# A change to a kernel

A Trainium2 kernel in raw Bass for eight cores. Each change is traced through the code before it is run; then its result is given, and at the end why.

## The inputs

From the reference program:

~~~python
kernel_name = 'mk_seq_postln_d1_jaxref_r4_d6ad85'
_drawn_inputs = setup_inputs
def setup_inputs(seed: int=0):
    np.random.seed(seed)
    _w = jnp.asarray
    def _L0_attn_setup():
        import jax, jax.numpy as jnp
        import numpy as np
        B, S, D = (8, 512, 256)
        key = jax.random.key(seed)
        kx, kw, kb = jax.random.split(key, 3)
        x = jax.random.normal(kx, (B, S, D), dtype=jnp.float32)
        W = jax.random.normal(kw, (3 * D, D), dtype=jnp.float32) * (1.0 / np.sqrt(D))
        b = jax.random.normal(kb, (3 * D,), dtype=jnp.float32) * 0.01
        return {'x': x, 'W': W, 'b': b}
    _L0_attn_in = _L0_attn_setup()
    def _L0_ffn_setup():
        import jax, jax.numpy as jnp
        import numpy as np
        EMB = 256
        FF = 4 * EMB
        def _ternary(w):
            scale = jnp.maximum(jnp.mean(jnp.abs(w)), 1e-08)
            w_t = jnp.clip(jnp.round(w / scale), -1.0, 1.0)
            return w + jax.lax.stop_gradient(w_t - w)
        key = jax.random.key(seed)
        kx, k1, k2, kb1, kb2 = jax.random.split(key, 5)
        x = jax.random.normal(kx, (4, 512, EMB), dtype=jnp.float32)
        lim1 = 1.0 / np.sqrt(EMB)
        lim2 = 1.0 / np.sqrt(FF)
        W1 = jax.random.uniform(k1, (FF, EMB), jnp.float32, -lim1, lim1)
        b1 = jax.random.uniform(kb1, (FF,), jnp.float32, -lim1, lim1)
        W2 = jax.random.uniform(k2, (EMB, FF), jnp.float32, -lim2, lim2)
        b2 = jax.random.uniform(kb2, (EMB,), jnp.float32, -lim2, lim2)
        return {'x': x, 'W1': W1, 'b1': b1, 'W2': W2, 'b2': b2}
    _L0_ffn_in = _L0_ffn_setup()
    _d = {'L0_attn_x': _L0_attn_in['x'], 'L0_attn_W': _L0_attn_in['W'], 'L0_attn_b': _L0_attn_in['b'], 'L0_ffn_W1': _L0_ffn_in['W1'], 'L0_ffn_b1': _L0_ffn_in['b1'], 'L0_ffn_W2': _L0_ffn_in['W2'], 'L0_ffn_b2': _L0_ffn_in['b2']}
    _x0 = _d['L0_attn_x']
    _d['L0_attn_x'] = jax.random.normal(jax.random.fold_in(jax.random.key(seed), 1), (8, 1024, 256), dtype=_x0.dtype)
    del _x0
    return _d
def setup_inputs(seed=0):
    import zlib
    import numpy as np
    out = dict(_drawn_inputs(seed))
    spreads = {}
    factors = {'L0_attn_b': 4.936, 'L0_ffn_b1': 23.028, 'L0_ffn_b2': 64.0}
    for name, (base, spread) in spreads.items():
        noise = np.random.default_rng([zlib.crc32(name.encode()), seed]).standard_normal(out[name].shape)
        drawn = base * np.exp(spread * noise) if base else spread * noise
        out[name] = jnp.asarray(drawn.astype(out[name].dtype))
    for name, factor in factors.items():
        out[name] = (out[name] * factor).astype(out[name].dtype)
    return out
~~~

## The kernel

This version passes the check below. Parts that the changes do not touch are left out, as marked.

~~~python
from contextlib import ExitStack
import concourse.bass as bass
from concourse import mybir
ALU = mybir.AluOpType
ACT = mybir.ActivationFunctionType
F32 = mybir.dt.float32
F32R = mybir.dt.float32r
AX_X = mybir.AxisListType.X
CORES = 8
P = 128
HALF = 512
LN_EPS = 1e-5
MIN_SCALE = 1e-8
W1, W2 = 0, 1
def postln_block_kernel(nc, x, x_t, w_qk, w_v, cols, rows, w1_t, w2_t, out):
    S, D = x.shape
    DC = D // P
    TILES = S // P
    NH = S // HALF
    TPH = HALF // P
    FF = w1_t.shape[2]
    FC = FF // P
    U = NH * FC
    DV = D + 2
    SCALE = 1.0 / D
    L = 2 * TILES
    assert D & (D - 1) == 0 and NH == 2 and DC == 2 and TILES == 8 and FC == 8
    PIECES = [(0, HALF // 2), (HALF // 2, HALF), (HALF, S)]
    def pieces_for(last_column):
        return len([a for a, _ in PIECES if a < last_column])
    with ExitStack() as ctx:
        def sb(name, shape, dt=F32):
            return ctx.enter_context(nc.sbuf_tensor(name, shape, dt))
        def sem(name):
            return ctx.enter_context(nc.semaphore(name))
        ones = sb("ones", [P, P])
        neg_half, eps, zero = sb("neg_half", [P, 1]), sb("eps", [P, 1]), sb("zero", [P, 1])
        gelu_of_zero = sb("gelu_of_zero", [P, 1])
        column = sb("column", [P, FC + P])
        b1_col, identity = column[:, 0:FC], column[:, FC:]
        b2_row = sb("b2_row", [P, D])
        bqk = sb("bqk", [P, DC])
        g_bias, v_bias = sb("g_bias", [P, DC]), sb("v_bias", [P, DV])
        m_hi, m_lo = sb("m_hi", [P, DC, D], F32R), sb("m_lo", [P, DC, D], F32R)
        wv_hi, wv_lo = sb("wv_hi", [P, DC, DV], F32R), sb("wv_lo", [P, DC, DV], F32R)
        w1 = sb("w1", [P, DC, FF], F32R)
        w2 = sb("w2", [P, FC, D], F32R)
        tern = [w1[:].rearrange("p a b -> p (a b)"), w2[:].rearrange("p a b -> p (a b)")]
        PARTS = 4
        PART = D * FF // P // PARTS
        abs_part, part_sum = sb("abs_part", [P, 2, PARTS]), sb("part_sum", [P, 2, 2])
        scale, cut = sb("scale", [P, 2]), sb("cut", [P, 2])
        CONSTS = 6
        xt_hi, xt_lo = sb("xt_hi", [P, DC, S], F32R), sb("xt_lo", [P, DC, S], F32R)
        g_hi, g_lo = sb("g_hi", [P, DC, S], F32R), sb("g_lo", [P, DC, S], F32R)
        v_scaled, v_hl = sb("v_scaled", [P, D]), sb("v_hl", [P, TILES, 2, D], F32R)
        p_f = sb("p_f", [P, 2, S])
        p_hi, p_lo = sb("p_hi", [P, TILES, S], F32R), sb("p_lo", [P, TILES, S], F32R)
        x1 = sb("x1", [P, TILES, D])
        s_max, s_bias = sb("s_max", [P, TILES]), sb("s_bias", [P, TILES])
        p_sum, p_rsum = sb("p_sum", [P, TILES]), sb("p_rsum", [P, TILES])
        stats, mean_var = sb("stats", [P, L, 6]), sb("mean_var", [P, L, 2])
        var_eps, neg_mean = sb("var_eps", [P, L]), sb("neg_mean", [P, L])
        rstd, shift = sb("rstd", [P, L]), sb("shift", [P, L])
        xt_raw = p_f[:].rearrange("p h (c n) -> p h c n", c=DC)
        h_f = p_f[:].rearrange("p a (c n) -> p (a c) n", n=HALF)
        RH = 4
        with ExitStack() as early:
            def sb_early(name, shape):
                return early.enter_context(nc.sbuf_tensor(name, shape, F32))
            abs_w = sb_early("abs_w", [P, 2, D * FF // P])
            wqk = sb_early("wqk", [P, DC, 2 * D + 2])
            wv_raw = sb_early("wv_raw", [P, DC, D])
            tern_raw = sb_early("tern_raw", [P, 2, D * FF // P])
            v_f = sb_early("v_f", [P, TILES, DV])
        wq, bq_bk, wk = wqk[:, :, 0:D], wqk[:, :, D:D + 2], wqk[:, :, D + 2:]
# ... lines 77 to 79 left out
        def second_half_in(p_part):
            return p_part[:].rearrange("p a (b n) -> p (a b) n", n=HALF)[:, 0:FC, :]
        h_hi, h_lo = [h0_hi[:], second_half_in(p_hi)], [h0_lo[:], second_half_in(p_lo)]
        psum = ctx.enter_context(nc.psum_tensor("psum", [P, 8, HALF], F32))
        SCORE_PAIRS = 3
        def ps_scores(j):
            return psum[:, 2 * (j % SCORE_PAIRS):2 * (j % SCORE_PAIRS) + 2, :]
        ps_m = psum[:, 0:DC, 0:D + 2]
        ps_bias = psum[:, 2, 0:2 * DC].rearrange("p (c z) -> p c z", z=2)
        ps_g = [psum[:, bank, :] for bank in (4, 5, 7, 6)]
        ps_v = [psum[:, bank, 0:DV] for bank in (6, 7, 2, 7, 6, 7, 6, 7)]
        ps_sums = psum[:, 6, 0:2]
        ACC = [7, 4, 6, 5, 7, 4, 6, 7, 4, 6, 7, 4, 6, 7, 4, 6]
        ps_acc = [psum[:, bank, :] for bank in ACC]
        def used_before(k):
            return max([n + 1 for n in range(k) if ACC[n] == ACC[k]])
        ps_t = psum[:, 2:2 + DC, :]
        UP = [0, 1, 5]
        ps_h = [psum[:, UP[u % len(UP)], :] for u in range(U)]
        wqk_loaded = [sem(f"wqk_loaded{f}") for f in range(DC)]
        wv_loaded, bv_loaded, b2_loaded, cols_loaded = sem("wv_loaded"), sem("bv_loaded"), sem("b2_loaded"), sem("cols_loaded")
        xt_loaded = [sem(f"xt_loaded{n}") for n in range(len(PIECES))]
        tern_loaded = [sem("w1_loaded"), sem("w2_loaded")]
        x_loaded = [sem(f"x_loaded{h}") for h in range(NH)]
        out_stored = sem("out_stored")
        const_set, bqk_set, dot_set = sem("const_set"), sem("bqk_set"), sem("dot_set")
        m_psum, bias_psum = sem("m_psum"), sem("bias_psum")
        m_hi_act, m_hi_dve, m_lo_set = sem("m_hi_act"), sem("m_hi_dve"), sem("m_lo_set")
        wv_hi_set, wv_lo_set, wb_hi_set, wb_lo_set, bias_set = sem("wv_hi_set"), sem("wv_lo_set"), sem("wb_hi_set"), sem("wb_lo_set"), sem("bias_set")
        sign_set, abs_set, abs_summed, abs_psum = sem("sign_set"), sem("abs_set"), sem("abs_summed"), sem("abs_psum")
        scale_set, cut_set, tern_set = sem("scale_set"), sem("cut_set"), sem("tern_set")
        xt_hi_set, xt_lo_set = sem("xt_hi_set"), sem("xt_lo_set")
        g_psum, g_hi_set, g_lo_set = sem("g_psum"), sem("g_hi_set"), sem("g_lo_set")
        v_psum, v_taken, v_scaled_set = sem("v_psum"), sem("v_taken"), sem("v_scaled_set")
# ... lines 114 to 121 left out
        b2_added = sem("b2_added")
# ... lines 123 to 127 left out
        def norms_by_act(count):
            return len([k for k in range(count) if k not in NORM_BY_DVE])
        def wait_normed(engine, count):
            engine.wait_ge(normed_act, norms_by_act(count))
            engine.wait_ge(normed_dve, count - norms_by_act(count))
        block = ctx.enter_context(nc.Block())
        @block.sync
        def _(sp):
            for f in range(DC):
                sp.dma_start(wqk[:, f, :], w_qk[:, f, :]).then_inc(wqk_loaded[f], 16)
            for n, (a, b) in enumerate(PIECES):
                half, first = a // HALF, a % HALF
                some = slice(first, first + b - a)
                sp.dma_start(xt_raw[:, half, :, some], x_t[half, :, :, some]).then_inc(xt_loaded[n], 16)
                if n == 1:
                    sp.dma_start(wv_raw[:], w_v).then_inc(wv_loaded, 16)
            sp.dma_start(v_bias[:, 0:D], rows[:, 0:D].broadcast_to([P, D])).then_inc(bv_loaded, 16)
            sp.dma_start(tern_raw[:, W1, :], w1_t.rearrange("p a b -> p (a b)")).then_inc(tern_loaded[W1], 16)
            sp.dma_start(tern_raw[:, W2, :], w2_t.rearrange("p a b -> p (a b)")).then_inc(tern_loaded[W2], 16)
            for h in range(NH):
                tiles = slice(h * TPH, (h + 1) * TPH)
                sp.dma_start(x1[:, tiles, :], x_view[:, tiles, :]).then_inc(x_loaded[h], 16)
            sp.dma_start(column[:], cols).then_inc(cols_loaded, 16)
            sp.dma_start(b2_row[:], rows[:, D:].broadcast_to([P, D])).then_inc(b2_loaded, 16)
            stores = 0
            for tiles in STORES:
                wait_normed(sp, TILES + tiles.stop)
                sp.dma_start(out_view[:, tiles, :], x1[:, tiles, :]).then_inc(out_stored, 16)
                stores += 1
            sp.wait_ge(out_stored, 16 * stores)
        @block.tensor
        def _(pe):
            def products(dst, terms, start=True, stop=True):
                for n, (lhs, rhs) in enumerate(terms):
                    last = nc.tensor.matmul(dst, lhs, rhs, start=start and n == 0,
                                            stop=stop and n == len(terms) - 1)
                return last
            def split_terms(l_hi, l_lo, r_hi, r_lo):
                return [(l_lo, r_hi), (l_hi, r_lo), (l_hi, r_hi)]
            def setup():
                pe.wait_ge(const_set, 1)
                for n in range(WARM_UP):
                    products(psum[:, 7, 0:P], [(ones[:], ones[:])])
                for f in range(DC):
                    pe.wait_ge(wqk_loaded[f], 16)
                    for c in range(DC):
                        last = nc.tensor.matmul(ps_m[:, c, :], wk[:, f, c * P:(c + 1) * P], wq_b[:, f, :],
                                                start=f == 0, stop=f == DC - 1)
                last.then_inc(m_psum, 1)
                for c in range(DC):
                    last = products(ps_bias[:, c, :], [(wq[:, f, c * P:(c + 1) * P], bq_bk[:, f, :])
                                                       for f in range(DC)])
                last.then_inc(bias_psum, 1)
            def values(j):
                rows_j = slice(j * P, (j + 1) * P)
                pe.wait_ge(xt_lo_set, pieces_for((j + 1) * P))
                if j == 0:
                    pe.wait_ge(wv_lo_set, 1)
                    pe.wait_ge(wb_lo_set, 1)
                elif j == 2:
                    pe.wait_ge(bias_set, 1)
                elif j == 3:
                    pe.wait_ge(v_taken, 2)
                elif j == TPH:
                    pe.wait_ge(scale_set, W1 + 1)
                elif j > TPH:
                    pe.wait_ge(g_lo_set, min(DC + j - TPH, NH * DC))
                    if j == TILES - 1:
                        pe.wait_ge(v_taken, j - 1)
                products(ps_v[j], [t for k in range(DC) for t in split_terms(
                    xt_hi[:, k, rows_j], xt_lo[:, k, rows_j], wv_hi[:, k, :], wv_lo[:, k, :])]).then_inc(v_psum, 1)
            def g_unit(u):
                half, c = u // DC, u % DC
                pe.wait_ge(xt_lo_set, pieces_for((half + 1) * HALF))
                if half:
                    pe.wait_ge(v_taken, TPH + c)
                columns = slice(half * HALF, (half + 1) * HALF)
                m_c = slice(c * P, (c + 1) * P)
                for k in range(DC):
                    if u == 0:
                        pe.wait_ge([m_hi_act, m_hi_dve][k], 1)
                    products(ps_g[u], [(m_hi[:, k, m_c], part[:, k, columns]) for part in (xt_lo, xt_hi)],
                             start=k == 0, stop=False)
                for k in range(DC):
                    if u == 0:
                        pe.wait_ge(m_lo_set, k + 1)
                    last = nc.tensor.matmul(ps_g[u], m_lo[:, k, m_c], xt_hi[:, k, columns], start=False,
                                            stop=k == DC - 1)
                last.then_inc(g_psum, 1)
            def scores(j):
                rows_j = slice(j * P, (j + 1) * P)
                if j % TPH == 0:
                    pe.wait_ge(g_lo_set, DC * (j // TPH + 1))
                if j == 0:
                    pe.wait_ge(xt_lo_set, len(PIECES))
                if j == 1:
                    pe.wait_ge(v_taken, 3)
                if j >= SCORE_PAIRS:
                    pe.wait_ge(exp_done, j - SCORE_PAIRS + 1)
                for half in range(NH):
                    columns = slice(half * HALF, (half + 1) * HALF)
                    last = products(ps_scores(j)[:, half, :], [t for k in range(DC) for t in split_terms(
                        g_hi[:, k, rows_j], g_lo[:, k, rows_j], xt_hi[:, k, columns], xt_lo[:, k, columns])])
                last.then_inc(s_psum, 1)
            def totals(n):
                if n == W1:
                    pe.wait_ge(bqk_set, 2)
                pe.wait_ge(abs_summed, n + 1)
                pe.wait_ge(v_taken, [1, 7][n])
                products(ps_sums, [(ones[:], part_sum[:, n, :])]).then_inc(abs_psum, 1)
            def mix_part(i, js):
                rows_i = slice(i * P, (i + 1) * P)
                if 0 in js:
                    if i == 0:
                        pe.wait_ge(v_taken, TILES)
                    elif i == 2:
                        pe.wait_ge(scale_set, W2 + 1)
# ... lines 245 to 262 left out
            def mix(i):
                mix_part(i, range(TILES))
            def first_mixes():
                for js in (range(TILES - 3), [TILES - 3], [TILES - 2], [TILES - 1]):
                    for i in range(FIRST):
                        mix_part(i, js)
            def transpose_half(half):
                wait_normed(pe, TPH * (half + 1))
                if half:
                    pe.wait_ge(t_lo_set, DC)
                else:
                    pe.wait_ge(cols_loaded, 16)
                    pe.wait_ge(exp_done, TILES)
                for c in range(DC):
                    for i in range(TPH):
                        last = nc.tensor.transpose(ps_t[:, c, i * P:(i + 1) * P],
                                                   x1[:, half * TPH + i, c * P:(c + 1) * P], identity[:])
                    last.then_inc(t_psum, 1)
            def up(u):
                half, f = u // FC, u % FC
                if f == 0:
                    pe.wait_ge(t_lo_set, DC * (half + 1))
                if u == 0:
                    pe.wait_ge(tern_set, 2 * PARTS)
                if u == 2:
                    pe.wait_ge(acc_free, 4)
                if u >= len(UP):
                    pe.wait_ge(gelu_done, u - len(UP) + 1)
                products(ps_h[u], [(w1[:, k, f * P:(f + 1) * P], part[:, half, k, :])
                                   for part in (x1t_lo, x1t_hi) for k in range(DC)]).then_inc(h_psum, 1)
            def down_part(t, fs):
# ... lines 294 to 303 left out
                if FC - 1 in fs:
                    last.then_inc(acc_psum, 1)
            def down(t):
                down_part(t, range(FC))
            def ups(units):
                for u in units:
                    up(u)
            setup()
            g_unit(0); g_unit(1)
            values(0); values(1); values(2)
            scores(0); values(3)
            totals(W1); scores(1)
            values(4); g_unit(2); scores(2)
            g_unit(3); values(5); scores(3)
# ... lines 318 to 335 left out
        def _(act):
            def xt_high(n):
                a, b = PIECES[n]
                act.wait_ge(xt_loaded[n], 16)
                nc.scalar.activation(xt_hi[:, :, a:b], xt_raw[:, a // HALF, :, a % HALF:a % HALF + b - a],
                                     ACT.Copy).then_inc(xt_hi_set, 1)
            def setup():
                xt_high(0)
                xt_high(1)
                act.wait_ge(wv_loaded, 16)
                nc.scalar.activation(wv_hi[:, :, 0:D], wv_raw[:], ACT.Copy).then_inc(wv_hi_set, 1)
                act.wait_ge(m_psum, 1)
                nc.scalar.activation(m_hi[:, 0, :], ps_m[:, 0, 0:D], ACT.Copy, scale=SCALE).then_inc(m_hi_act, 1)
                xt_high(2)
            def sign(n):
                act.wait_ge(tern_loaded[n], 16)
                nc.scalar.activation(tern[n], tern_raw[:, n, :], ACT.Sign).then_inc(sign_set, 1)
            def sums(n, parts):
                act.wait_ge(tern_loaded[n], 16)
                for k in parts:
                    some = slice(k * PART, (k + 1) * PART)
# ... lines 357 to 370 left out
            def p_high(j):
                act.wait_ge(exp_done, j + 1)
                nc.scalar.activation(p_hi[:, j, :], p_f[:, j % 2, :], ACT.Copy).then_inc(p_hi_set, 1)
            def v_high(j):
                act.wait_ge(rsum_set, j + 1)
                nc.scalar.activation(v_hl[:, j, 0, :], v_f[:, j, 0:D], ACT.Copy,
                                     scale=p_rsum[:, j:j + 1]).then_inc(v_hi_set, 1)
            def normalise(k):
                i = k % TILES
                act.wait_ge(shift_set, norms_by_act(k + 1))
                nc.scalar.activation(x1[:, i, :], x1[:, i, :], ACT.Identity, bias=shift[:, k:k + 1],
                                     scale=rstd[:, k:k + 1]).then_inc(normed_act, 1)
            def t_high(half):
                act.wait_ge(tern_set, 2 * PARTS)
                for c in range(DC):
                    act.wait_ge(t_psum, DC * half + c + 1)
                    nc.scalar.activation(x1t_hi[:, half, c, :], ps_t[:, c, :], ACT.Copy).then_inc(t_hi_set, 1)
# ... lines 388 to 395 left out
            def h_high(u):
                act.wait_ge(gelu_done, u + 1)
                act.wait_ge(acc_psum, TILES if u >= FC else 1)
                nc.scalar.activation(h_hi[u // FC][:, u % FC, :], h_f[:, u % RH, :], ACT.Copy).then_inc(h_hi_act, 1)
            def load_gelu():
                act.wait_ge(const_set, CONSTS)
                nc.scalar.activation(gelu_of_zero[:], zero[:], ACT.Gelu)
# ... lines 403 to 447 left out
        def _(dve):
            def xt_low(n):
                a, b = PIECES[n]
                dve.wait_ge(xt_hi_set, n + 1)
                nc.vector.tensor_tensor(xt_lo[:, :, a:b], xt_raw[:, a // HALF, :, a % HALF:a % HALF + b - a],
                                        xt_hi[:, :, a:b].bitcast(F32), ALU.subtract).then_inc(xt_lo_set, 1)
            def setup():
                nc.vector.memset(ones[:], 1.0).then_inc(const_set, 1)
                nc.vector.memset(neg_half[:], -0.5).then_inc(const_set, 1)
                nc.vector.memset(eps[:], LN_EPS).then_inc(const_set, 1)
                nc.vector.memset(zero[:], 0.0).then_inc(const_set, 1)
                nc.vector.memset(part_sum[:], 0.0).then_inc(const_set, 1)
                nc.vector.memset(v_bias[:, D:DV], 0.0).then_inc(const_set, 1)
                for f in range(DC):
                    dve.wait_ge(wqk_loaded[f], 16)
                nc.vector.tensor_tensor(bqk[:], bq_bk[:, :, 0], bq_bk[:, :, 1], ALU.mult).then_inc(bqk_set, 1)
                dve.wait_ge(const_set, CONSTS)
                dve.wait_ge(bqk_set, 1)
                nc.vector.tensor_reduce(part_sum[:, W1, 1:2], bqk[:], AX_X, ALU.add).then_inc(bqk_set, 1)
                xt_low(0)
                xt_low(1)
                dve.wait_ge(m_psum, 1)
                nc.vector.tensor_scalar(m_hi[:, 1, :], ps_m[:, 1, 0:D], SCALE, None, ALU.mult).then_inc(m_hi_dve, 1)
                dve.wait_ge(m_hi_act, 1)
                dve.wait_ge(m_hi_dve, 1)
                for k in range(DC):
                    nc.vector.scalar_tensor_tensor(m_lo[:, k, :], ps_m[:, k, 0:D], SCALE, m_hi[:, k, :].bitcast(F32),
                                                   ALU.mult, ALU.subtract).then_inc(m_lo_set, 1)
                nc.vector.tensor_scalar(wv_hi[:, :, D:DV], ps_m[:, :, D:D + 2], SCALE, None, ALU.mult).then_inc(wb_hi_set, 1)
                dve.wait_ge(wb_hi_set, 1)
                nc.vector.scalar_tensor_tensor(wv_lo[:, :, D:DV], ps_m[:, :, D:D + 2], SCALE,
                                               wv_hi[:, :, D:DV].bitcast(F32), ALU.mult, ALU.subtract).then_inc(wb_lo_set, 1)
                dve.wait_ge(bias_psum, 1)
                nc.vector.tensor_scalar(g_bias[:], ps_bias[:, :, 1], SCALE, None, ALU.mult).then_inc(bias_set, 1)
                dve.wait_ge(wv_hi_set, 1)
                nc.vector.tensor_tensor(wv_lo[:, :, 0:D], wv_raw[:], wv_hi[:, :, 0:D].bitcast(F32),
                                        ALU.subtract).then_inc(wv_lo_set, 1)
            def dot_bias():
                dve.wait_ge(abs_psum, W1 + 1)
                nc.vector.tensor_scalar(v_bias[:, D:D + 1], ps_sums[:, 1:2], SCALE, None, ALU.mult).then_inc(dot_set, 1)
                dve.wait_ge(dot_set, 1)
                dve.wait_ge(v_taken, 3)
                nc.vector.tensor_scalar(v_f[:, 0:3, D], v_f[:, 0:3, D], v_bias[:, D:D + 1], None,
                                        ALU.add).then_inc(dot_set, 1)
            def take_values(j):
                if j == 0:
                    dve.wait_ge(bv_loaded, 16)
                    dve.wait_ge(const_set, CONSTS)
                dve.wait_ge(v_psum, j + 1)
                nc.vector.tensor_tensor(v_f[:, j, :], ps_v[j], v_bias[:], ALU.add).then_inc(v_taken, 1)
            def g_low(u):
                half, c = u // DC, u % DC
                columns = slice(half * HALF, (half + 1) * HALF)
                dve.wait_ge(g_hi_set, u + 1)
                nc.vector.scalar_tensor_tensor(g_lo[:, c, columns], ps_g[u], g_bias[:, c:c + 1],
                                               g_hi[:, c, columns].bitcast(F32), ALU.add, ALU.subtract).then_inc(g_lo_set, 1)
            def abs_sums(n):
                dve.wait_ge(abs_set, PARTS * (n + 1))
                nc.vector.tensor_reduce(part_sum[:, n, 0:1], abs_part[:, n, :], AX_X, ALU.add).then_inc(abs_summed, 1)
            def thresholds(n):
                dve.wait_ge(abs_psum, n + 1)
                nc.vector.tensor_scalar(scale[:, n:n + 1], ps_sums[:, 0:1], 1.0 / (D * FF), MIN_SCALE,
                                        ALU.mult, ALU.max).then_inc(scale_set, 1)
                dve.wait_ge(scale_set, n + 1)
                nc.vector.tensor_scalar(cut[:, n:n + 1], scale[:, n:n + 1], 0.5, None, ALU.mult).then_inc(cut_set, 1)
            def ternary(n, part):
                dve.wait_ge(cut_set, n + 1)
                dve.wait_ge(sign_set, n + 1)
                some = slice(part * PART, (part + 1) * PART)
                nc.vector.scalar_tensor_tensor(tern[n][:, some], abs_w[:, n, some], cut[:, n:n + 1],
                                               tern[n][:, some].bitcast(F32), ALU.is_gt, ALU.mult).then_inc(tern_set, 1)
            def row_max(j):
                dve.wait_ge(s_psum, j + 1)
                nc.vector.tensor_reduce(s_max[:, j:j + 1], ps_scores(j).rearrange("p a n -> p (a n)"),
                                        AX_X, ALU.max, negate=True).then_inc(max_set, 1)
            def exp_bias(j):
                t = v_f[:, j, D:D + 1]
                if j == 0:
                    dve.wait_ge(dot_set, 2)
                dve.wait_ge(v_taken, j + 1)
                dve.wait_ge(max_set, j + 1)
                nc.vector.scalar_tensor_tensor(s_bias[:, j:j + 1], s_max[:, j:j + 1], t, t,
                                               ALU.subtract, ALU.add).then_inc(bias_ready, 1)
            def softmax_sums(j):
                dve.wait_ge(exp_done, j + 1)
                nc.vector.reciprocal(p_rsum[:, j:j + 1], p_sum[:, j:j + 1]).then_inc(rsum_set, 1)
            def p_low(j):
                dve.wait_ge(p_hi_set, j + 1)
                nc.vector.tensor_tensor(p_lo[:, j, :], p_f[:, j % 2, :], p_hi[:, j, :].bitcast(F32),
                                        ALU.subtract).then_inc(p_lo_set, 1)
            def add_low(k):
                i = k % TILES
# ... lines 540 to 551 left out
            def norm_stats(k):
                dve.wait_ge(acc_free, k + 1)
                nc.vector.bn_stats(stats[:, k, :], x1[:, k % TILES, :]).then_inc(stats_set, 1)
            def mean_variance(k):
                dve.wait_ge(stats_set, k + 1)
                nc.vector.bn_aggr(mean_var[:, k, :], stats[:, k, :]).then_inc(mv_set, 1)
# ... lines 558 to 572 left out
            def h_high(u):
                dve.wait_ge(gelu_done, u + 1)
                dve.wait_ge(acc_psum, TILES if u >= FC else 1)
                nc.vector.tensor_copy(h_hi[u // FC][:, u % FC, :], h_f[:, u % RH, :]).then_inc(h_hi_dve, 1)
            def h_low(u):
                if u in H_HIGH_ACT:
                    dve.wait_ge(h_hi_act, len([n for n in H_HIGH_ACT if n <= u]))
                else:
                    dve.wait_ge(h_hi_dve, len([n for n in range(u + 1) if n not in H_HIGH_ACT]))
                nc.vector.tensor_tensor(h_lo[u // FC][:, u % FC, :], h_f[:, u % RH, :],
                                        h_hi[u // FC][:, u % FC, :].bitcast(F32), ALU.subtract).then_inc(h_lo_set, 1)
            def h_halves(units):
                for n, u in enumerate(units):
# ... lines 586 to 588 left out
                        h_low(u - 1)
                h_low(units[-1])
            setup()
            xt_low(2)
            g_low(0)
            g_low(1)
            take_values(0)
            take_values(1)
            take_values(2)
            abs_sums(W1)
            for j in range(TILES):
                row_max(j)
                if j:
                    softmax_sums(j - 1)
                else:
                    dot_bias()
                exp_bias(j)
                if j == 0:
                    take_values(3)
                    thresholds(W1)
                    ternary(W1, 0)
                if j == 5:
# ... lines 611 to 660 left out
        def _(pool):
            def v_low(j):
                pool.wait_ge(rsum_set, j + 1)
                if j:
                    pool.wait_ge(v_lo_set, j)
                nc.gpsimd.tensor_tensor(v_scaled[:], v_f[:, j, 0:D], p_rsum[:, j:j + 1].broadcast_to([P, D]),
                                        ALU.mult).then_inc(v_scaled_set, 1)
                pool.wait_ge(v_hi_set, j + 1)
                pool.wait_ge(v_scaled_set, j + 1)
                nc.gpsimd.tensor_tensor(v_hl[:, j, 1, :], v_scaled[:], v_hl[:, j, 0, :].bitcast(F32),
                                        ALU.subtract).then_inc(v_lo_set, 1)
            def norm_factors(k):
                with_shift = k not in NORM_BY_DVE
                pool.wait_ge(mv_set, k + 1)
                nc.gpsimd.tensor_tensor(var_eps[:, k:k + 1], mean_var[:, k, 1:2], eps[:], ALU.add).then_inc(eps_set, 1)
                if with_shift:
                    nc.gpsimd.tensor_tensor(neg_mean[:, k:k + 1], zero[:], mean_var[:, k, 0:1], ALU.subtract)
                pool.wait_ge(eps_set, k + 1)
                nc.gpsimd.tensor_tensor(rstd[:, k:k + 1], var_eps[:, k:k + 1], neg_half[:], ALU.pow).then_inc(rstd_set, 1)
                if with_shift:
                    pool.wait_ge(rstd_set, k + 1)
                    nc.gpsimd.tensor_tensor(shift[:, k:k + 1], neg_mean[:, k:k + 1], rstd[:, k:k + 1],
                                            ALU.mult).then_inc(shift_set, 1)
            def add_b2(half):
                pool.wait_ge(t_psum, DC * (half + 1))
                if half == 0:
                    pool.wait_ge(b2_loaded, 16)
                for i in range(half * TPH, (half + 1) * TPH):
                    nc.gpsimd.tensor_tensor(x1[:, i, :], x1[:, i, :], b2_row[:], ALU.add).then_inc(b2_added, 1)
            pool.wait_ge(const_set, CONSTS)
            for j in range(TILES):
                v_low(j)
            for k in range(6):
                norm_factors(k)
            add_b2(0)
            for k in range(6, 8):
                norm_factors(k)
            add_b2(1)
            for k in range(8, L):
                norm_factors(k)
WARM_UP = 5
FIRST = 3
H_HIGH_ACT = [3, 5, 6, 7, 9, 11, 13, 15]
NORM_BY_DVE = [3, 7, 12, 13, 14, 15]
STORES = [slice(a, b) for a, b in ((0, 2), (2, 4), (4, 6), (6, 7), (7, 8))]
_INS = ["x", "x_t", "w_qk", "w_v", "cols", "rows", "w1_t", "w2_t"]
def kernel(L0_attn_x, L0_attn_W, L0_attn_b, L0_ffn_W1, L0_ffn_b1, L0_ffn_W2, L0_ffn_b2):
    import numpy as np
    import concourse.bacc as bacc
    from concourse import mybir as _mybir
    from concourse.bass_utils import run_bass_kernel_spmd as run
    x, W, b, W1_, b1, W2_, b2 = (np.asarray(a) for a in (
        L0_attn_x, L0_attn_W, L0_attn_b, L0_ffn_W1, L0_ffn_b1, L0_ffn_W2, L0_ffn_b2))
    B, S, D = x.shape
    FF = W1_.shape[0]
    DC, FC, TILES, NH = D // P, FF // P, S // P, S // HALF
    assert B == CORES
    def chunks(a, n):
        return a.reshape(n, P, -1).transpose(1, 0, 2)
    shared = {
        "w_qk": chunks(np.concatenate([W[:D], b[:D, None], b[D:2 * D, None], W[D:2 * D]], axis=1), DC),
        "w_v": chunks(W[2 * D:].T, DC),
        "cols": np.concatenate([b1.reshape(FC, P).T, np.eye(P, dtype=x.dtype)], axis=1),
        "rows": np.concatenate([b[2 * D:], b2]).reshape(1, 2 * D),
        "w1_t": chunks(W1_.T, DC),
        "w2_t": chunks(W2_.T, FC),
    }
    x_t = x.reshape(B, P, NH, TILES // NH, DC, P).transpose(0, 2, 5, 4, 3, 1).reshape(B, NH, P, DC, HALF)
    shared = {n: np.ascontiguousarray(a) for n, a in shared.items()}
    in_maps = [{f"in_{n}": a for n, a in {
        **shared, "x": np.ascontiguousarray(x[c]), "x_t": np.ascontiguousarray(x_t[c])}.items()} for c in range(CORES)]
    nc = bacc.Bacc("TRN2", target_bir_lowering=False, num_devices=CORES)
    args = [nc.dram_tensor(f"in_{n}", in_maps[0][f"in_{n}"].shape, _mybir.dt.from_np(in_maps[0][f"in_{n}"].dtype),
                           kind="ExternalInput").ap() for n in _INS]
    out = nc.dram_tensor("out_0", (S, D), _mybir.dt.from_np(x.dtype), kind="ExternalOutput").ap()
    postln_block_kernel(nc, *args, out)
    r = run(nc, in_maps, core_ids=list(range(CORES)))
    return np.stack([r.results[c]["out_0"] for c in range(CORES)])
~~~

## The check

Each version is built for the chip and then run in the instruction-level simulator with its race detector on. The run must end, and the outputs must be finite and agree with the reference within bounds. A version can fail by a data race, a semaphore race, a deadlock, NaN or inf, wrong values, a read of memory that it has not written, or a refusal by the build. The simulator fills memory that was never written with NaN and refuses most reads of bytes that still belong to an earlier tile.

## Change 1, to the kernel above

~~~diff
--- before.py
+++ after.py
@@ -12,7 +12,7 @@
 LN_EPS = 1e-5
 MIN_SCALE = 1e-8
 W1, W2 = 0, 1
-def postln_block_kernel(nc, x, x_t, w_qk, w_v, cols, rows, w1_t, w2_t, out):
+def postln_block_kernel(nc, x, x_t, w_qk, w_v, cols, w1_t, w2_t, out):
     S, D = x.shape
     DC = D // P
     TILES = S // P
@@ -25,7 +25,6 @@
     SCALE = 1.0 / D
     L = 2 * TILES
     assert D & (D - 1) == 0 and NH == 2 and DC == 2 and TILES == 8 and FC == 8
-    PIECES = [(0, HALF // 2), (HALF // 2, HALF), (HALF, S)]
     def pieces_for(last_column):
         return len([a for a, _ in PIECES if a < last_column])
     with ExitStack() as ctx:
@@ -36,11 +35,12 @@
         ones = sb("ones", [P, P])
         neg_half, eps, zero = sb("neg_half", [P, 1]), sb("eps", [P, 1]), sb("zero", [P, 1])
         gelu_of_zero = sb("gelu_of_zero", [P, 1])
-        column = sb("column", [P, FC + P])
-        b1_col, identity = column[:, 0:FC], column[:, FC:]
-        b2_row = sb("b2_row", [P, D])
+        column = sb("column", [P, FC + P + D])
+        b1_col, identity, b2_row = column[:, 0:FC], column[:, FC:FC + P], column[:, FC + P:]
+        wv_in = sb("wv_in", [P, DC * D + DV])
+        wv_raw, v_bias = wv_in[:, 0:DC * D].rearrange("p (c d) -> p c d", c=DC), wv_in[:, DC * D:]
         bqk = sb("bqk", [P, DC])
-        g_bias, v_bias = sb("g_bias", [P, DC]), sb("v_bias", [P, DV])
+        g_bias = sb("g_bias", [P, DC])
         m_hi, m_lo = sb("m_hi", [P, DC, D], F32R), sb("m_lo", [P, DC, D], F32R)
         wv_hi, wv_lo = sb("wv_hi", [P, DC, DV], F32R), sb("wv_lo", [P, DC, DV], F32R)
         w1 = sb("w1", [P, DC, FF], F32R)
@@ -49,8 +49,9 @@
         PARTS = 4
         PART = D * FF // P // PARTS
         abs_part, part_sum = sb("abs_part", [P, 2, PARTS]), sb("part_sum", [P, 2, 2])
+        dot_sum = sb("dot_sum", [P, 2])
         scale, cut = sb("scale", [P, 2]), sb("cut", [P, 2])
-        CONSTS = 6
+        CONSTS = 7
         xt_hi, xt_lo = sb("xt_hi", [P, DC, S], F32R), sb("xt_lo", [P, DC, S], F32R)
         g_hi, g_lo = sb("g_hi", [P, DC, S], F32R), sb("g_lo", [P, DC, S], F32R)
         v_scaled, v_hl = sb("v_scaled", [P, D]), sb("v_hl", [P, TILES, 2, D], F32R)
@@ -62,7 +63,9 @@
         stats, mean_var = sb("stats", [P, L, 6]), sb("mean_var", [P, L, 2])
         var_eps, neg_mean = sb("var_eps", [P, L]), sb("neg_mean", [P, L])
         rstd, shift = sb("rstd", [P, L]), sb("shift", [P, L])
-        xt_raw = p_f[:].rearrange("p h (c n) -> p h c n", c=DC)
+        def xt_raw(n):
+            a, b = PIECES[n]
+            return p_f[:].rearrange("p h n -> p (h n)")[:, DC * a:DC * b].rearrange("p (c n) -> p c n", c=DC)
         h_f = p_f[:].rearrange("p a (c n) -> p (a c) n", n=HALF)
         RH = 4
         with ExitStack() as early:
@@ -70,7 +73,6 @@
                 return early.enter_context(nc.sbuf_tensor(name, shape, F32))
             abs_w = sb_early("abs_w", [P, 2, D * FF // P])
             wqk = sb_early("wqk", [P, DC, 2 * D + 2])
-            wv_raw = sb_early("wv_raw", [P, DC, D])
             tern_raw = sb_early("tern_raw", [P, 2, D * FF // P])
             v_f = sb_early("v_f", [P, TILES, DV])
         wq, bq_bk, wk = wqk[:, :, 0:D], wqk[:, :, D:D + 2], wqk[:, :, D + 2:]
@@ -87,7 +89,8 @@
         ps_m = psum[:, 0:DC, 0:D + 2]
         ps_bias = psum[:, 2, 0:2 * DC].rearrange("p (c z) -> p c z", z=2)
         ps_g = [psum[:, bank, :] for bank in (4, 5, 7, 6)]
-        ps_v = [psum[:, bank, 0:DV] for bank in (6, 7, 2, 7, 6, 7, 6, 7)]
+        ps_dot = psum[:, 2, 2 * DC:2 * DC + 2]
+        ps_v = [psum[:, bank, 0:DV] for bank in (6, 7, 3, 2, 6, 7, 6, 7)]
         ps_sums = psum[:, 6, 0:2]
         ACC = [7, 4, 6, 5, 7, 4, 6, 7, 4, 6, 7, 4, 6, 7, 4, 6]
         ps_acc = [psum[:, bank, :] for bank in ACC]
@@ -97,14 +100,14 @@
         UP = [0, 1, 5]
         ps_h = [psum[:, UP[u % len(UP)], :] for u in range(U)]
         wqk_loaded = [sem(f"wqk_loaded{f}") for f in range(DC)]
-        wv_loaded, bv_loaded, b2_loaded, cols_loaded = sem("wv_loaded"), sem("bv_loaded"), sem("b2_loaded"), sem("cols_loaded")
+        wv_loaded, cols_loaded = sem("wv_loaded"), sem("cols_loaded")
         xt_loaded = [sem(f"xt_loaded{n}") for n in range(len(PIECES))]
         tern_loaded = [sem("w1_loaded"), sem("w2_loaded")]
         x_loaded = [sem(f"x_loaded{h}") for h in range(NH)]
         out_stored = sem("out_stored")
         const_set, bqk_set, dot_set = sem("const_set"), sem("bqk_set"), sem("dot_set")
-        m_psum, bias_psum = sem("m_psum"), sem("bias_psum")
-        m_hi_act, m_hi_dve, m_lo_set = sem("m_hi_act"), sem("m_hi_dve"), sem("m_lo_set")
+        m_psum, bias_psum, dot_psum = sem("m_psum"), sem("bias_psum"), sem("dot_psum")
+        m_hi_set, m_lo_set = sem("m_hi_set"), sem("m_lo_set")
         wv_hi_set, wv_lo_set, wb_hi_set, wb_lo_set, bias_set = sem("wv_hi_set"), sem("wv_lo_set"), sem("wb_hi_set"), sem("wb_lo_set"), sem("bias_set")
         sign_set, abs_set, abs_summed, abs_psum = sem("sign_set"), sem("abs_set"), sem("abs_summed"), sem("abs_psum")
         scale_set, cut_set, tern_set = sem("scale_set"), sem("cut_set"), sem("tern_set")
@@ -133,22 +136,22 @@
         block = ctx.enter_context(nc.Block())
         @block.sync
         def _(sp):
+            def load_piece(n):
+                a, b = PIECES[n]
+                piece = x_t[P * DC * a:P * DC * b].rearrange("(p c n) -> p c n", p=P, c=DC)
+                sp.dma_start(xt_raw(n), piece).then_inc(xt_loaded[n], 16)
             for f in range(DC):
-                sp.dma_start(wqk[:, f, :], w_qk[:, f, :]).then_inc(wqk_loaded[f], 16)
-            for n, (a, b) in enumerate(PIECES):
-                half, first = a // HALF, a % HALF
-                some = slice(first, first + b - a)
-                sp.dma_start(xt_raw[:, half, :, some], x_t[half, :, :, some]).then_inc(xt_loaded[n], 16)
-                if n == 1:
-                    sp.dma_start(wv_raw[:], w_v).then_inc(wv_loaded, 16)
-            sp.dma_start(v_bias[:, 0:D], rows[:, 0:D].broadcast_to([P, D])).then_inc(bv_loaded, 16)
+                sp.dma_start(wqk[:, f, :], w_qk[f, :, :]).then_inc(wqk_loaded[f], 16)
+            load_piece(0)
+            sp.dma_start(wv_in[:, 0:DC * D + D], w_v).then_inc(wv_loaded, 16)
+            load_piece(1)
+            load_piece(2)
             sp.dma_start(tern_raw[:, W1, :], w1_t.rearrange("p a b -> p (a b)")).then_inc(tern_loaded[W1], 16)
             sp.dma_start(tern_raw[:, W2, :], w2_t.rearrange("p a b -> p (a b)")).then_inc(tern_loaded[W2], 16)
             for h in range(NH):
                 tiles = slice(h * TPH, (h + 1) * TPH)
                 sp.dma_start(x1[:, tiles, :], x_view[:, tiles, :]).then_inc(x_loaded[h], 16)
             sp.dma_start(column[:], cols).then_inc(cols_loaded, 16)
-            sp.dma_start(b2_row[:], rows[:, D:].broadcast_to([P, D])).then_inc(b2_loaded, 16)
             stores = 0
             for tiles in STORES:
                 wait_normed(sp, TILES + tiles.stop)
@@ -178,16 +181,17 @@
                     last = products(ps_bias[:, c, :], [(wq[:, f, c * P:(c + 1) * P], bq_bk[:, f, :])
                                                        for f in range(DC)])
                 last.then_inc(bias_psum, 1)
+                pe.wait_ge(bqk_set, 2)
+                products(ps_dot, [(ones[:], dot_sum[:])]).then_inc(dot_psum, 1)
             def values(j):
                 rows_j = slice(j * P, (j + 1) * P)
                 pe.wait_ge(xt_lo_set, pieces_for((j + 1) * P))
                 if j == 0:
                     pe.wait_ge(wv_lo_set, 1)
                     pe.wait_ge(wb_lo_set, 1)
-                elif j == 2:
+                elif j == 3:
                     pe.wait_ge(bias_set, 1)
-                elif j == 3:
-                    pe.wait_ge(v_taken, 2)
+                    pe.wait_ge(dot_set, 1)
                 elif j == TPH:
                     pe.wait_ge(scale_set, W1 + 1)
                 elif j > TPH:
@@ -205,7 +209,7 @@
                 m_c = slice(c * P, (c + 1) * P)
                 for k in range(DC):
                     if u == 0:
-                        pe.wait_ge([m_hi_act, m_hi_dve][k], 1)
+                        pe.wait_ge(m_hi_set, k + 1)
                     products(ps_g[u], [(m_hi[:, k, m_c], part[:, k, columns]) for part in (xt_lo, xt_hi)],
                              start=k == 0, stop=False)
                 for k in range(DC):
@@ -221,7 +225,7 @@
                 if j == 0:
                     pe.wait_ge(xt_lo_set, len(PIECES))
                 if j == 1:
-                    pe.wait_ge(v_taken, 3)
+                    pe.wait_ge(v_taken, 4)
                 if j >= SCORE_PAIRS:
                     pe.wait_ge(exp_done, j - SCORE_PAIRS + 1)
                 for half in range(NH):
@@ -230,8 +234,6 @@
                         g_hi[:, k, rows_j], g_lo[:, k, rows_j], xt_hi[:, k, columns], xt_lo[:, k, columns])])
                 last.then_inc(s_psum, 1)
             def totals(n):
-                if n == W1:
-                    pe.wait_ge(bqk_set, 2)
                 pe.wait_ge(abs_summed, n + 1)
                 pe.wait_ge(v_taken, [1, 7][n])
                 products(ps_sums, [(ones[:], part_sum[:, n, :])]).then_inc(abs_psum, 1)
@@ -276,7 +278,7 @@
                 for c in range(DC):
                     for i in range(TPH):
                         last = nc.tensor.transpose(ps_t[:, c, i * P:(i + 1) * P],
-                                                   x1[:, half * TPH + i, c * P:(c + 1) * P], identity[:])
+                                                   x1[:, half * TPH + i, c * P:(c + 1) * P], identity)
                     last.then_inc(t_psum, 1)
             def up(u):
                 half, f = u // FC, u % FC
@@ -309,9 +311,10 @@
                 for u in units:
                     up(u)
             setup()
+            values(0); values(1)
             g_unit(0); g_unit(1)
-            values(0); values(1); values(2)
-            scores(0); values(3)
+            values(2); values(3)
+            scores(0)
             totals(W1); scores(1)
             values(4); g_unit(2); scores(2)
             g_unit(3); values(5); scores(3)
@@ -337,15 +340,15 @@
             def xt_high(n):
                 a, b = PIECES[n]
                 act.wait_ge(xt_loaded[n], 16)
-                nc.scalar.activation(xt_hi[:, :, a:b], xt_raw[:, a // HALF, :, a % HALF:a % HALF + b - a],
-                                     ACT.Copy).then_inc(xt_hi_set, 1)
+                nc.scalar.activation(xt_hi[:, :, a:b], xt_raw(n), ACT.Copy).then_inc(xt_hi_set, 1)
             def setup():
                 xt_high(0)
+                act.wait_ge(wv_loaded, 16)
+                nc.scalar.activation(wv_hi[:, :, 0:D], wv_raw, ACT.Copy).then_inc(wv_hi_set, 1)
                 xt_high(1)
-                act.wait_ge(wv_loaded, 16)
-                nc.scalar.activation(wv_hi[:, :, 0:D], wv_raw[:], ACT.Copy).then_inc(wv_hi_set, 1)
-                act.wait_ge(m_psum, 1)
-                nc.scalar.activation(m_hi[:, 0, :], ps_m[:, 0, 0:D], ACT.Copy, scale=SCALE).then_inc(m_hi_act, 1)
+                act.wait_ge(wb_lo_set, 1)
+                for k in range(DC):
+                    nc.scalar.activation(m_hi[:, k, :], ps_m[:, k, 0:D], ACT.Copy, scale=SCALE).then_inc(m_hi_set, 1)
                 xt_high(2)
             def sign(n):
                 act.wait_ge(tern_loaded[n], 16)
@@ -449,7 +452,7 @@
             def xt_low(n):
                 a, b = PIECES[n]
                 dve.wait_ge(xt_hi_set, n + 1)
-                nc.vector.tensor_tensor(xt_lo[:, :, a:b], xt_raw[:, a // HALF, :, a % HALF:a % HALF + b - a],
+                nc.vector.tensor_tensor(xt_lo[:, :, a:b], xt_raw(n),
                                         xt_hi[:, :, a:b].bitcast(F32), ALU.subtract).then_inc(xt_lo_set, 1)
             def setup():
                 nc.vector.memset(ones[:], 1.0).then_inc(const_set, 1)
@@ -457,44 +460,39 @@
                 nc.vector.memset(eps[:], LN_EPS).then_inc(const_set, 1)
                 nc.vector.memset(zero[:], 0.0).then_inc(const_set, 1)
                 nc.vector.memset(part_sum[:], 0.0).then_inc(const_set, 1)
-                nc.vector.memset(v_bias[:, D:DV], 0.0).then_inc(const_set, 1)
+                nc.vector.memset(dot_sum[:], 0.0).then_inc(const_set, 1)
+                nc.vector.memset(v_bias[:, D + 1:DV], 0.0).then_inc(const_set, 1)
                 for f in range(DC):
                     dve.wait_ge(wqk_loaded[f], 16)
                 nc.vector.tensor_tensor(bqk[:], bq_bk[:, :, 0], bq_bk[:, :, 1], ALU.mult).then_inc(bqk_set, 1)
                 dve.wait_ge(const_set, CONSTS)
                 dve.wait_ge(bqk_set, 1)
-                nc.vector.tensor_reduce(part_sum[:, W1, 1:2], bqk[:], AX_X, ALU.add).then_inc(bqk_set, 1)
+                nc.vector.tensor_reduce(dot_sum[:, 0:1], bqk[:], AX_X, ALU.add).then_inc(bqk_set, 1)
                 xt_low(0)
-                xt_low(1)
+                dve.wait_ge(wv_hi_set, 1)
+                nc.vector.tensor_tensor(wv_lo[:, :, 0:D], wv_raw, wv_hi[:, :, 0:D].bitcast(F32),
+                                        ALU.subtract).then_inc(wv_lo_set, 1)
                 dve.wait_ge(m_psum, 1)
-                nc.vector.tensor_scalar(m_hi[:, 1, :], ps_m[:, 1, 0:D], SCALE, None, ALU.mult).then_inc(m_hi_dve, 1)
-                dve.wait_ge(m_hi_act, 1)
-                dve.wait_ge(m_hi_dve, 1)
-                for k in range(DC):
-                    nc.vector.scalar_tensor_tensor(m_lo[:, k, :], ps_m[:, k, 0:D], SCALE, m_hi[:, k, :].bitcast(F32),
-                                                   ALU.mult, ALU.subtract).then_inc(m_lo_set, 1)
                 nc.vector.tensor_scalar(wv_hi[:, :, D:DV], ps_m[:, :, D:D + 2], SCALE, None, ALU.mult).then_inc(wb_hi_set, 1)
                 dve.wait_ge(wb_hi_set, 1)
                 nc.vector.scalar_tensor_tensor(wv_lo[:, :, D:DV], ps_m[:, :, D:D + 2], SCALE,
                                                wv_hi[:, :, D:DV].bitcast(F32), ALU.mult, ALU.subtract).then_inc(wb_lo_set, 1)
+                xt_low(1)
+                for k in range(DC):
+                    dve.wait_ge(m_hi_set, k + 1)
+                    nc.vector.scalar_tensor_tensor(m_lo[:, k, :], ps_m[:, k, 0:D], SCALE, m_hi[:, k, :].bitcast(F32),
+                                                   ALU.mult, ALU.subtract).then_inc(m_lo_set, 1)
                 dve.wait_ge(bias_psum, 1)
+                dve.wait_ge(dot_psum, 1)
                 nc.vector.tensor_scalar(g_bias[:], ps_bias[:, :, 1], SCALE, None, ALU.mult).then_inc(bias_set, 1)
-                dve.wait_ge(wv_hi_set, 1)
-                nc.vector.tensor_tensor(wv_lo[:, :, 0:D], wv_raw[:], wv_hi[:, :, 0:D].bitcast(F32),
-                                        ALU.subtract).then_inc(wv_lo_set, 1)
-            def dot_bias():
-                dve.wait_ge(abs_psum, W1 + 1)
-                nc.vector.tensor_scalar(v_bias[:, D:D + 1], ps_sums[:, 1:2], SCALE, None, ALU.mult).then_inc(dot_set, 1)
-                dve.wait_ge(dot_set, 1)
-                dve.wait_ge(v_taken, 3)
-                nc.vector.tensor_scalar(v_f[:, 0:3, D], v_f[:, 0:3, D], v_bias[:, D:D + 1], None,
-                                        ALU.add).then_inc(dot_set, 1)
+                nc.vector.tensor_scalar(v_bias[:, D:D + 1], ps_dot[:, 0:1], SCALE, None, ALU.mult).then_inc(dot_set, 1)
             def take_values(j):
                 if j == 0:
-                    dve.wait_ge(bv_loaded, 16)
+                    dve.wait_ge(wv_loaded, 16)
                     dve.wait_ge(const_set, CONSTS)
+                    dve.wait_ge(dot_set, 1)
                 dve.wait_ge(v_psum, j + 1)
-                nc.vector.tensor_tensor(v_f[:, j, :], ps_v[j], v_bias[:], ALU.add).then_inc(v_taken, 1)
+                nc.vector.tensor_tensor(v_f[:, j, :], ps_v[j], v_bias, ALU.add).then_inc(v_taken, 1)
             def g_low(u):
                 half, c = u // DC, u % DC
                 columns = slice(half * HALF, (half + 1) * HALF)
@@ -522,8 +520,6 @@
                                         AX_X, ALU.max, negate=True).then_inc(max_set, 1)
             def exp_bias(j):
                 t = v_f[:, j, D:D + 1]
-                if j == 0:
-                    dve.wait_ge(dot_set, 2)
                 dve.wait_ge(v_taken, j + 1)
                 dve.wait_ge(max_set, j + 1)
                 nc.vector.scalar_tensor_tensor(s_bias[:, j:j + 1], s_max[:, j:j + 1], t, t,
@@ -589,22 +585,20 @@
                         h_low(u - 1)
                 h_low(units[-1])
             setup()
+            take_values(0)
+            take_values(1)
             xt_low(2)
             g_low(0)
             g_low(1)
-            take_values(0)
-            take_values(1)
             take_values(2)
+            take_values(3)
             abs_sums(W1)
             for j in range(TILES):
                 row_max(j)
                 if j:
                     softmax_sums(j - 1)
-                else:
-                    dot_bias()
                 exp_bias(j)
                 if j == 0:
-                    take_values(3)
                     thresholds(W1)
                     ternary(W1, 0)
                 if j == 5:
@@ -684,9 +678,9 @@
             def add_b2(half):
                 pool.wait_ge(t_psum, DC * (half + 1))
                 if half == 0:
-                    pool.wait_ge(b2_loaded, 16)
+                    pool.wait_ge(cols_loaded, 16)
                 for i in range(half * TPH, (half + 1) * TPH):
-                    nc.gpsimd.tensor_tensor(x1[:, i, :], x1[:, i, :], b2_row[:], ALU.add).then_inc(b2_added, 1)
+                    nc.gpsimd.tensor_tensor(x1[:, i, :], x1[:, i, :], b2_row, ALU.add).then_inc(b2_added, 1)
             pool.wait_ge(const_set, CONSTS)
             for j in range(TILES):
                 v_low(j)
@@ -698,12 +692,13 @@
             add_b2(1)
             for k in range(8, L):
                 norm_factors(k)
-WARM_UP = 5
+WARM_UP = 6
 FIRST = 3
 H_HIGH_ACT = [3, 5, 6, 7, 9, 11, 13, 15]
 NORM_BY_DVE = [3, 7, 12, 13, 14, 15]
 STORES = [slice(a, b) for a, b in ((0, 2), (2, 4), (4, 6), (6, 7), (7, 8))]
-_INS = ["x", "x_t", "w_qk", "w_v", "cols", "rows", "w1_t", "w2_t"]
+PIECES = [(0, 256), (256, 512), (512, 1024)]
+_INS = ["x", "x_t", "w_qk", "w_v", "cols", "w1_t", "w2_t"]
 def kernel(L0_attn_x, L0_attn_W, L0_attn_b, L0_ffn_W1, L0_ffn_b1, L0_ffn_W2, L0_ffn_b2):
     import numpy as np
     import concourse.bacc as bacc
@@ -718,14 +713,14 @@
     def chunks(a, n):
         return a.reshape(n, P, -1).transpose(1, 0, 2)
     shared = {
-        "w_qk": chunks(np.concatenate([W[:D], b[:D, None], b[D:2 * D, None], W[D:2 * D]], axis=1), DC),
-        "w_v": chunks(W[2 * D:].T, DC),
-        "cols": np.concatenate([b1.reshape(FC, P).T, np.eye(P, dtype=x.dtype)], axis=1),
-        "rows": np.concatenate([b[2 * D:], b2]).reshape(1, 2 * D),
+        "w_qk": np.concatenate([W[:D], b[:D, None], b[D:2 * D, None], W[D:2 * D]], axis=1).reshape(DC, P, -1),
+        "w_v": np.concatenate([chunks(W[2 * D:].T, DC).reshape(P, -1), np.broadcast_to(b[2 * D:], (P, D))], axis=1),
+        "cols": np.concatenate([b1.reshape(FC, P).T, np.eye(P, dtype=x.dtype), np.broadcast_to(b2, (P, D))], axis=1),
         "w1_t": chunks(W1_.T, DC),
         "w2_t": chunks(W2_.T, FC),
     }
-    x_t = x.reshape(B, P, NH, TILES // NH, DC, P).transpose(0, 2, 5, 4, 3, 1).reshape(B, NH, P, DC, HALF)
+    x_t = x.reshape(B, P, TILES, DC, P).transpose(0, 4, 3, 2, 1).reshape(B, P, DC, S)
+    x_t = np.concatenate([x_t[:, :, :, first:last].reshape(B, -1) for first, last in PIECES], axis=1)
     shared = {n: np.ascontiguousarray(a) for n, a in shared.items()}
     in_maps = [{f"in_{n}": a for n, a in {
         **shared, "x": np.ascontiguousarray(x[c]), "x_t": np.ascontiguousarray(x_t[c])}.items()} for c in range(CORES)]
~~~

### Trace

1. The diff in order.
- Signature: `rows` goes; `PIECES` moves to module level with the same values.
- SBUF: `column` grows to 392 columns and holds `b2_row`. `wv_in` [P, 770] holds `wv_raw` and `v_bias`. `dot_sum` is new, `CONSTS` is 7, `xt_raw` becomes a function over flat `p_f`, and `wv_raw` leaves the early region.
- PSUM: `ps_dot` is bank 2, columns 4-5. `ps_v` banks become 6, 7, 3, 2, 6, 7, 6, 7.
- Semaphores: `bv_loaded`, `b2_loaded`, `m_hi_act`, `m_hi_dve` go; `dot_psum`, `m_hi_set` come.
- Loads are repacked and reordered.
- PE: a dot product in setup, changed waits in values 2, 3 and scores 1, values 0 and 1 before `g_unit(0)`, values 3 before scores 0.
- ACT: both `m_hi` halves, after `wb_lo_set`.
- DVE: setup reordered, `dot_bias` gone, takes moved.
- Pool: waits `cols_loaded`. Host: new layouts, `WARM_UP` 6.

2. Does the 1-D `x_t` carry the same numbers? The old reshape reads row s as p*8 + half*4 + tile and gives column tile*128+p within a half. The new transpose (0,4,3,2,1) gives [B, d, c, tile, p], hence column tile*128+p of 1024. The pieces are flattened as p, c, n with lengths 65536, 65536, 131072. The kernel slices `P * DC * a:P * DC * b`, that is 0:65536, 65536:131072, 131072:262144. These agree, as does `"(p c n) -> p c n"`.

3. Other operands. `w_qk` is [2,128,514] and `w_qk[f, :, :]` gives rows f*128+p, as before. `w_v` is [128, 512+256] against `wv_in[:, 0:768]`. `cols` is 8+128+256 = 392 wide, matching `column[:]`; `b2_row` starts at 136. Shapes agree, and all are float32.

4. Who writes `v_bias`? It is columns 512-769 of `wv_in`. The DMA fills 512-767, the `tensor_scalar` of `ps_dot` fills 768, and the memset of `v_bias[:, D + 1:DV]` fills 769. No two overlap. `take_values(0)` waits `wv_loaded` 16, `const_set` 7 and `dot_set` 1, so all three writers are covered, including the same-engine ones.

5. Constants: ones, neg_half, eps, zero, part_sum, dot_sum and the `v_bias` tail make seven increments, equal to `CONSTS`. The reduce into `dot_sum[:, 0:1]` follows `wait_ge(const_set, CONSTS)` and `bqk_set` 1. PE waits `bqk_set` 2, so both columns of `dot_sum` are written before the matmul. `part_sum[:, W1, 1]` now stays 0 and nobody uses its total.

6. Does the dot matmul damage `ps_bias` in the same bank? It starts a group, which clears the bits over bank 2. The Trainium skill's PSUM page says bits are cleared, not data, and both `ps_bias` groups have already issued their last matmul. DVE waits `bias_psum` and `dot_psum` before reading bank 2, so no PE write coincides with that read.

7. Banks 2 and 3 for values. `values(2)` writes bank 3, which no earlier instruction used. `values(3)` writes bank 2 after `bias_set` 1 and `dot_set` 1, the increments of the two DVE reads. `scores(1)` covers banks 2 and 3 and waits `v_taken` 4, so both takes are finished.

8. The other banks.
- Bank 6: `values(0)`; totals W1 waits `v_taken` 1; `values(4)` waits `scale_set` 1, after the DVE read; `g_unit(3)` waits `v_taken` 5; `values(6)` waits `g_lo_set` 4.
- Bank 7: warm-up and `values(1)` are both PE, in order; `g_unit(2)` waits `v_taken` 4; `values(5)` waits `g_lo_set` 3; `values(7)` waits `v_taken` 6.
- Banks 4 and 5: g units 0 and 1, then `scores(2)`, behind the `g_lo_set` 2 of `scores(0)`.

9. Can ACT and DVE collide on `ps_m` (banks 0, 1)? DVE reads both banks for `wb_hi` and `wb_lo`; ACT starts after `wait_ge(wb_lo_set, 1)`. Then `m_lo` k=0 reads bank 0 after `m_hi_set` 1, while ACT may read bank 1; `m_lo` k=1 waits `m_hi_set` 2. At no time do both read one bank. `scores(0)` overwrites banks 0 and 1 after g units that waited `m_lo_set` 2.

10. Is there a cycle in the new order? ACT: piece 0, `wv_hi`, piece 1, then `wb_lo_set`. DVE: `bqk_set` 2, xt_low 0, `wv_lo`, `m_psum`, wb, xt_low 1, `m_lo`, `bias_psum`, `dot_psum`. PE setup needs only loads, `const_set` 1 and `bqk_set` 2, so it finishes. `values(0)` needs xt_low 0, `wv_lo` and `wb_lo`, all before DVE's first wait on `m_hi_set`. ACT then gives `m_hi`, and DVE reaches `dot_set` and the takes. PE issues values 0 and 1 before g units, while DVE takes 0 and 1 before g_low 0. g_low 0 and 1 precede takes 2 and 3, matching PE's g units then values 2 and 3. `scores(0)` needs xt_low 2, which waits only on ACT. No loop appears.

11. `g_low(0)` reads `g_bias`. `take_values(0)` waits `dot_set` 1, from an instruction after the `g_bias` write on the FIFO queue, and `g_unit(0)` does not need it. The body of `g_high` is left out. DVE's own read follows that wait on `dot_set` 1.

12. Dot term: formerly added later to `v_f[:, 0:3, D]` and by `v_bias` from j=3. Now `v_bias[:, D]` is set before the first take, so every j gets it once. `exp_bias` waits `v_taken` j+1. Same values.

13. `xt_raw(n)` covers flat columns 0:512, 512:1024, 1024:2048 of `p_f`. Exponentials overwrite `p_f` only after scores 0, which waits `xt_lo_set` 3; each xt_low follows its xt_high. No overwrite is early.

14. Early region: it was abs_w 16384, wqk 4112, wv_raw 2048, tern_raw 16384, v_f 8256 = 47184 bytes, and now 45136. Later tensors on top (lines left out) see `tern_raw` and `v_f` 2048 bytes lower. `h_high` waits `acc_psum` 1, hence a finished mix, hence all `v_hl`; `t_high` waits `tern_set` 8 and transposes of normalised tiles. Those waits cover both buffers wherever they lie.

15. Space. ones 512, four smalls 16, column 1568, wv_in 3080, bqk and g_bias 16, m 4096, wv 4128, w1 and w2 16384, sums/scale/cut 72, xt 16384, g 16384, v_scaled 1024, v_hl 16384, p_f 8192, p_hi/p_lo 65536, x1 8192, statistics 896: total 162864. The late tensors, taken as x1t hi/lo 16384 plus h0 hi/lo 32768, give 212016. The usable space is about 212,800, leaving about 800. Rounding each tensor to 32 bytes adds 304, so 212320 still fits. The late shapes are partly unseen, so a small risk stays.

16. `b2_row`: Pool waits `cols_loaded` 16, which now covers it. `identity` is already an access pattern. `PIECES` is defined before `kernel` is called.

17. Forecast: no fault was met. The riskiest new access is `values(3)` writing bank 2, where bias and dot results were read; `pe.wait_ge(dot_set, 1)` together with `bias_set` closes it. SBUF space is the remaining doubt. A pass is expected.

Verdict before the run: it passes the check (chance of passing: 90 in 100).

### Result

The version passed the check. It also gave the right result on a Trainium2 chip.

## Why change 1 passed

A near version failed with a data race:

~~~text
PsumBankConflict: PSUM bank conflict (core 0): DVE READ(psum) and the earlier PE WRITE(psum) both use PSUM bank 2, partitions 0-31, and nothing orders them: the earlier instruction is PE instruction #15 and engine DVE is only synchronized with PE instructions through #14.
Prior Instruction I-99 :  PE Matmult wait:S[bqk_set]>=2 out=[dt.float32@psum_set+1028:[[4096, 128], [1, 2]]] in=[dt.float32@dot_sum_set:[[2, 128], [1, 2]], dt.float32@ones_set:[[128, 128], [1, 128]]] start_tensor_calc=True stop_tensor_calc=True tile_size=(128, 128) tile_position=(0, 0)  update:S[dot_psum]++1
[cut]
~~~

From that version to this one:

~~~diff
--- before.py
+++ after.py
@@ -484,6 +484,6 @@
                                                    ALU.mult, ALU.subtract).then_inc(m_lo_set, 1)
                 dve.wait_ge(bias_psum, 1)
+                dve.wait_ge(dot_psum, 1)
                 nc.vector.tensor_scalar(g_bias[:], ps_bias[:, :, 1], SCALE, None, ALU.mult).then_inc(bias_set, 1)
-                dve.wait_ge(dot_psum, 1)
                 nc.vector.tensor_scalar(v_bias[:, D:D + 1], ps_dot[:, 0:1], SCALE, None, ALU.mult).then_inc(dot_set, 1)
             def take_values(j):
~~~

The weakest place is PSUM bank 2. `ps_dot` takes `psum[:, 2, 2 * DC:2 * DC + 2]`, which is columns 4-5, right beside `ps_bias` in columns 0-3. PE issues the dot product after the matmul that increments `bias_psum`, so `dve.wait_ge(bias_psum, 1)` does not cover it.

The near version read `ps_bias` into `g_bias` with only that wait, and placed `dve.wait_ge(dot_psum, 1)` after the read. Its message names the PE matmul I-99, which writes `psum_set+1028`: 2*512+4, hence bank 2, column 4. DVE was synchronized only through PE instruction #14, and the dot product is #15. The message as printed here does not show the DVE instruction. The code identifies it: the `g_bias` read is the only DVE read of bank 2 that stands after the wait on `bias_psum` (#14) and before the wait on `dot_psum` (#15), and the only difference is the moved wait.

The passing version waits for `dot_psum` before either read. Different columns do not help. The deciding rule is in the message and on the Trainium skill's PSUM page: two engines must be kept apart by bank and quadrant, not by address. That page also says that the first matmul of a group clears bits rather than data, so the finished `ps_bias` sums survive the dot product.

Bank 2 is handed on safely too, since `values(3)` waits `bias_set` and `dot_set`, the increments of both reads.

The trace in hindsight. Step 6 decided it: PE's dot product and DVE's bias read share bank 2, and both waits stand before the read. Step 7 closed the next hand-over.

Recounted: the 162864 and 212016 bytes of step 15, the 304 of rounding, and the 47184 and 45136 of step 14 all hold.

Left-out lines carried part of steps 11 (`g_high`), 13 (the exponentials), 14 (the mix) and 15 (the late shapes, taken as assumed). The result settles the space doubt of step 15, since the build accepted the kernel. It also shows that no race was found in the overlay of step 14.

To carry over. When a new matmul is placed in a PSUM bank that already holds another result, check that each VectorE or ScalarE read of that bank waits for the matmul, or the matmul waits for the read, even if the columns differ.
